# A change to a kernel

A Trainium2 kernel in raw Bass. Each change is traced through the code before it is run; then its result is given, and at the end why.

## The inputs

From the reference program:

~~~python
kernel_name = 'mk_prb_d2_jaxref_r4_e6f30c'
~~~

The reference program's inputs, by name, type and shape:

~~~text
L0_attn_x: float32 [8, 512, 256]
L0_attn_Wq: float32 [256, 1024]
L0_attn_bq: float32 [1024]
L0_attn_Wk: float32 [256, 1024]
L0_attn_bk: float32 [1024]
L0_attn_Wv: float32 [256, 1024]
L0_attn_bv: float32 [1024]
L0_attn_Wo: float32 [1024, 256]
L0_attn_bo: float32 [256]
L0_ffn_weight_int8: int8 [256, 256]
L0_ffn_weight_scale: float32 [256, 1]
L0_ffn_bias: float32 [256]
L1_attn_compare_left: float32 [256, 64]
L1_attn_compare_right: float32 [256, 64]
L1_attn_threshold: float32 [1]
L1_attn_gate_bias: float32 [1]
L1_ffn_W_r: float32 [256, 256]
L1_ffn_W_k: float32 [256, 256]
L1_ffn_W_v: float32 [256, 256]
L1_ffn_mu_r: float32 [256]
L1_ffn_mu_k: float32 [256]
~~~

## The kernel

This version passes the check below. Parts that the changes do not touch are left out, as marked.

~~~python
import concourse.bass as bass
from concourse import mybir
from contextlib import ExitStack
NB = 8
SQ = 512
D = 256
H = 16
L = 64
P = 128
NT = SQ // P
KT = D // P
NP = H // 2
# ... lines 13 to 15 left out
AHEAD = 5
# ... lines 17 to 21 left out
TOFF = [sum(P * (NT - a) for a in range(j)) for j in range(NT + 1)]
# ... lines 23 to 25 left out
HL = L // 2
C_QK = 0
C_V = C_QK + KT * NP * D
C_O = C_V + KT * H * L
C_LR = C_O + NP * D
C_WR = C_LR + KT * 4 * L
# ... lines 32 to 35 left out
def build(nc, x_d, weights_d, w8_d, bqk_d, vec_d, thr_d, gate_d, tab_d, out_d):
    f32, f16, bf16 = mybir.dt.float32, mybir.dt.float16, mybir.dt.bfloat16
# ... lines 38 to 45 left out
    with ctx:
        def sb(name, shape, dt):
            return ctx.enter_context(nc.sbuf_tensor(name, shape, dt))
        def sem(name):
            return ctx.enter_context(nc.semaphore(name))
        x_sb = sb("x_sb", [P, NB * NT, D], f32)
        xs = [[sb(f"xs{c}{u}", [P, KT, SQ], f16) for c in "hl"] for u in range(2)]
        wh = sb("wh", [P, C_END], f16)
        wl = sb("wl", [P, C_END], f16)
# ... lines 55 to 71 left out
        thr = sb("thr", [P, 1], f32)
        gate = sb("gate", [P, 1], f32)
        amax = sb("amax", [P, NB], f32)
        wmax = sb("wmax", [P, NG], f32)
        wall = sb("wall", [P, NG], f32)
        sc = sb("sc", [P, NG], f32)
        inv = sb("inv", [P, NG], f32)
        bvs = sb("bvs", [P, NP], f32)
        xmax1 = sb("xmax1", [P, 1], f32)
        xscale = sb("xscale", [P, 1], f32)
        rscale = sb("rscale", [P, 1], f32)
        sc_vo = sb("sc_vo", [P, 1], f32)
        sc_c = sb("sc_c", [P, 1], f32)
        thr_c = sb("thr_c", [P, 1], f32)
        sc_hr = sb("sc_hr", [P, 1], f32)
        sc_hv = sb("sc_hv", [P, 1], f32)
        omu = sb("omu", [P, 4], f32)
        ARENA = 112 * 1024 // 4
        arena = sb("arena", [P, ARENA], f32)
        def carver():
            at = [0]
            def carve(cols, dt=f32):
                words = (cols * (4 if dt == f32 else 2) + 3) // 4
                a = arena[:, at[0]:at[0] + words]
                at[0] += words
                assert at[0] <= ARENA, at[0]
                return a if dt == f32 else a.bitcast(dt)
            return carve
        scr = nc.dram_tensor("scr", (2, 2, 4, P, SQ), f16).ap()
        mscr = nc.dram_tensor("mscr", (3, 5, P), f32).ap()
        xscr = nc.dram_tensor("xscr", (NB, 2, P, KT, SQ), f16).ap()
        banks = [ctx.enter_context(nc.psum_tensor(f"bank{i}", [P, 512], f32)) for i in range(8)]
        carve = carver()
        t_ec, t_es, t_oc, t_os = (carve(SQ) for _ in range(4))
        r_e, r_o = (carve(SQ) for _ in range(2))
        hi_e, hi_o, lo_e, lo_o = (carve(SQ, f16) for _ in range(4))
        qs = [carve(4 * SQ, f16).rearrange("p (h s) -> p h s", h=4) for _ in range(2)]
        kd = [carve(4 * SQ, f16).rearrange("p (h s) -> p h s", h=4) for _ in range(2)]
        kz = [carve(4 * SQ, f16).rearrange("p (h s) -> p h s", h=4) for _ in range(2)]
        vf = carve(NT * P).rearrange("p (t c) -> p t c", t=NT)
        pr_all = carve(4 * OFF[NT])
# ... lines 113 to 118 stand in the diff
        otl = otl_all.bitcast(f16).rearrange("p (n s) -> p n s", n=NO)
        xqf_all = carve(KT * SQ)
        xqf = xqf_all.rearrange("p (k s) -> p k s", k=KT)
        xq_all = carve(KT * SQ, bf16)
        xq = xq_all.rearrange("p (k s) -> p k s", k=KT)
        fft = carve(2 * D)
        wst_qk = pr_all[:, 0:C_V]
        tabraw = ptf_all[:, 0:2 * SQ].rearrange("p (a s) -> p a s", a=2)
        w8st = ptf_all[:, 2 * SQ:2 * SQ + 2 * KT * D].bitcast(i32)
        wst_v = oth_all[:, 0:C_O - C_V]
        wst_r = carve(C_LR - C_O)
        xn1 = [a[:, C_O - C_V:].rearrange("p (t d) -> p t d", t=NT) for a in (oth_all, otl_all)]
        diag = otl_all[:, 0:4 * P].rearrange("p (a c) -> p a c", a=4)
        def columns_of(a):
            return [a.bitcast(f16)[:, i * KT * SQ:(i + 1) * KT * SQ].rearrange("p (k s) -> p k s", k=KT) for i in range(2)]
        def columns(b):
            if b < 2:
                return [t[:] for t in xs[b]]
            if b == NB - 2:
                return [t.bitcast(f16).rearrange("p (k s) -> p k s", k=KT) for t in (fft, xq_all)]
            return columns_of(oth_all[:, C_O - C_V:] if b == NB - 1 else xqf_all)
        nm = sb("nm", [P, 4, NT], f32)
        sm = sb("sm", [P, 4, NT], f32)
        rc = sb("rc", [P, 4, NT], f32)
        carve = carver()
        xn3 = carve(NT * D).rearrange("p (t d) -> p t d", t=NT)
        xn3h = [carve(NT * D, f16).rearrange("p (t d) -> p t d", t=NT) for _ in range(2)]
        xn3l = [carve(NT * D, f16).rearrange("p (t d) -> p t d", t=NT) for _ in range(2)]
        xf3 = carve(KT * (SQ + 1)).rearrange("p (k s) -> p k s", k=KT)
        xt3h = carve(KT * SQ, f16).rearrange("p (k s) -> p k s", k=KT)
        xt3l = carve(KT * SQ, f16).rearrange("p (k s) -> p k s", k=KT)
        ls3 = carve(SQ, f16)
        rh3 = carve(SQ, f16)
        rl3 = carve(SQ, f16)
        mixt = carve(4 * SQ).rearrange("p (a s) -> p a s", a=4)
        mix = carve(4 * SQ).rearrange("p (a s) -> p a s", a=4)
        mixh = carve(4 * SQ, f16).rearrange("p (a s) -> p a s", a=4)
        mixl = carve(4 * SQ, f16).rearrange("p (a s) -> p a s", a=4)
        pt3h = carve(NT * SQ, f16).rearrange("p (j s) -> p j s", j=NT)
        pt3l = carve(NT * SQ, f16).rearrange("p (j s) -> p j s", j=NT)
        rg = [carve(KT * SQ).rearrange("p (k s) -> p k s", k=KT) for _ in range(2)]
        kr = carve(KT * SQ).rearrange("p (k s) -> p k s", k=KT)
        kk = carve(KT * SQ).rearrange("p (k s) -> p k s", k=KT)
        kkh = carve(KT * SQ, f16).rearrange("p (k s) -> p k s", k=KT)
        kkl = carve(KT * SQ, f16).rearrange("p (k s) -> p k s", k=KT)
# ... lines 164 to 197 left out
        spread_in = sem("spread_in")
        wt_mm = sem("wt_mm")
        gdiag_done = sem("gdiag_done")
        wall_done = sem("wall_done")
        dset = sem("dset")
        qk_hi = sem("qk_hi")
        qk_lo = sem("qk_lo")
        wv_hi = sem("wv_hi")
        wv_lo = sem("wv_lo")
        wo_hi = sem("wo_hi")
        wo_lo = sem("wo_lo")
        wr_hi = sem("wr_hi")
        wr_lo = sem("wr_lo")
        w8_done = sem("w8_done")
        xm_done = sem("xm_done")
        setup_done = sem("setup_done")
        tab_done = sem("tab_done")
        xq_step = sem("xq_step")
        xq_done = sem("xq_done")
        kz_zero = sem("kz_zero")
        e_mm = sem("e_mm")
        o_mm = sem("o_mm")
        te_done = sem("te_done")
        to_done = sem("to_done")
        r0_done = sem("r0_done")
        r1_done = sem("r1_done")
        hie_done = sem("hie_done")
        hio_done = sem("hio_done")
        loe_done = sem("loe_done")
        loo_done = sem("loo_done")
        hie_sent = sem("hie_sent")
        hio_sent = sem("hio_sent")
        loe_sent = sem("loe_sent")
        loo_sent = sem("loo_sent")
        q_in = [sem(f"q_in{u}") for u in range(2)]
        k_in = [sem(f"k_in{u}") for u in range(2)]
        v_mm = sem("v_mm")
        vf_done = sem("vf_done")
        s_done = sem("s_done")
        max_done = sem("max_done")
        exp_done = sem("exp_done")
# ... lines 239 to 244 stand in the diff
        otl_done = sem("otl_done")
        f_mm = sem("f_mm")
        f_done = sem("f_done")
        fb_done = sem("fb_done")
        fx_done = sem("fx_done")
        wo_mm = sem("wo_mm")
        x1_done = sem("x1_done")
        dve_passed = sem("dve_passed")
        pool_passed = sem("pool_passed")
        xn3_done = sem("xn3_done")
        xn3h_done = sem("xn3h_done")
        xn3l_done = sem("xn3l_done")
        tr3_mm = sem("tr3_mm")
        xf3_done = sem("xf3_done")
        xt3h_done = sem("xt3h_done")
        xt3l_done = sem("xt3l_done")
        lr_mm = sem("lr_mm")
        lrh_done = sem("lrh_done")
        lrl_done = sem("lrl_done")
        mixt_done = sem("mixt_done")
        mix_done = sem("mix_done")
        mixh_done = sem("mixh_done")
        mixl_done = sem("mixl_done")
        c_mm = sem("c_mm")
        nb3_step = sem("nb3_step")
        nb3_done = sem("nb3_done")
        exp3_done = sem("exp3_done")
        pm3_done = sem("pm3_done")
        norm3_done = sem("norm3_done")
        pt3_mm = sem("pt3_mm")
        pt3h_done = sem("pt3h_done")
        pt3l_done = sem("pt3l_done")
        av3_mm = sem("av3_mm")
        r_mm = sem("r_mm")
        k_mm = sem("k_mm")
        vv_mm = sem("vv_mm")
        er_done = sem("er_done")
        st3_step = sem("st3_step")
        kr_done = sem("kr_done")
        kk_done = sem("kk_done")
        kkh_done = sem("kkh_done")
# ... lines 286 to 293 left out
        def absent(n):
            return not 0 <= n < NR
        def shared_copies(n):
            return 0 <= n < NB
        def after(engine, s, count):
            if not isinstance(count, int) or count > 0:
                engine.wait_ge(s, count)
# ... lines 301 to 315 left out
        def staged(g):
            if g in (G_Q, G_K):
                return wst_qk.rearrange("p (a q c) -> p a q c", q=4, c=L)[:, :, PAIR[g], :]
# ... lines 319 to 323 left out
        def halves(g):
            a = g - G_Q
            for e in range(2):
                for pp in range(2):
                    src = wst_qk.rearrange("p (kq x) -> p kq x", x=8 * L)[:, :, pp * 4 * L:(pp + 1) * 4 * L]
                    src = src.rearrange("p kq (c i) -> p kq c i", i=L)[:, :, PAIR[g], e * HL:(e + 1) * HL]
                    at = (2 * a + e) * P + pp * L
                    yield src, [w[:, C_QK:C_V].rearrange("p (kq x) -> p kq x", x=8 * L)[:, :, at:at + L]
                                .rearrange("p kq (s i) -> p kq s i", s=2) for w in (wh, wl)]
        def wgroup(w, g):
            if g in (G_Q, G_K):
                return w[:, C_QK:C_V].rearrange("p (a q c) -> p a q c", q=4, c=L)[:, :, PAIR[g], :]
# ... lines 336 to 341 left out
        pj, wo, sx, sy, sz, pt0, pt1, ob = banks
        def two_rows(a):
            return a[:].unsqueeze(1).broadcast_to([P, 2, D])
        def o_bank(f):
            return wo if f < AHEAD else pj
# ... lines 347 to 359 left out
        def _(sp):
# ... lines 361 to 398 left out
            def move_queries(quad, par):
                f = 2 * quad
                after(sp, q_in[par], 64 * (quad // 2))
# ... lines 402 to 405 left out
                after(sp, s_done, 12 * (quad - 1))
                for piece, sent in enumerate((hie_sent, hio_sent, loe_sent, loo_sent)):
# ... lines 408 to 410 left out
            def move_keys(quad, par):
                f = 2 * quad + 1
                after(sp, k_in[par], 96 * (quad // 2))
# ... lines 414 to 417 left out
                after(sp, s_done, 12 * (quad - 1))
                sp.wait_ge(kz_zero, 2)
                for piece, sent in enumerate((hie_sent, hio_sent, loe_sent, loo_sent)):
# ... lines 421 to 423 left out
                    if piece < 2:
                        sp.dma_start(kd[par][at:at + HL], rows).then_inc(k_in[par], 16)
                        sp.dma_start(kd[par][L + at:L + at + HL], rows).then_inc(k_in[par], 16)
# ... lines 427 to 462 left out
        def _(pool):
# ... lines 464 to 476 left out
            for g, by, dsts in ((G_Q, L ** -0.5, (cosq, sinq)), (G_K, 1.0, (cosk, sink))):
                for a, dst in enumerate(dsts):
                    last = pool.tensor_scalar(dst[:], tabraw[:, a], sc[:, g:g + 1], by, ALU.mult, ALU.mult)
                last.then_inc(tab_done, 1)
            def rotate(f):
# ... lines 482 to 485 left out
                after(pool, loe_done, f)
                pool.tensor_tensor(r_e, t_ec, t_os, ALU.subtract).then_inc(r0_done, 1)
                after(pool, loo_done, f)
                pool.tensor_tensor(r_o, t_es, t_oc, ALU.add).then_inc(r1_done, 1)
            def low_e(f):
# ... lines 491 to 493 left out
                after(pool, loe_sent, 16 * f)
                pool.tensor_tensor(lo_e, r_e, hi_e, ALU.subtract).then_inc(loe_done, 1)
            def low_o(f):
# ... lines 497 to 499 left out
                after(pool, loo_sent, 16 * f)
                pool.tensor_tensor(lo_o, r_o, hi_o, ALU.subtract).then_inc(loo_done, 1)
            def normalise(n, h, par):
                if absent(n):
# ... lines 504 to 521 left out
            def ring(n):
                b, r = n // NP - 1, n % NP
                normalise(n, 1, n % 2)
                rotate(n + AHEAD - 1)
                low_e(n + AHEAD - 1)
                low_o(n + AHEAD - 1)
# ... lines 528 to 532 left out
            for n in range(-AHEAD, NR):
# ... lines 534 to 537 left out
            def rows_low(n, par):
# ... lines 539 to 541 left out
                pool.tensor_tensor(xn3l[par], xn3, xn3h[par], ALU.subtract).then_inc(xn3l_done, 1)
# ... lines 543 to 549 left out
            def mix_low(n, a):
# ... lines 551 to 553 left out
                pool.tensor_tensor(mixl[:, a, :], mix[:, a, :], mixh[:, a, :], ALU.subtract).then_inc(mixl_done, 1)
# ... lines 555 to 560 left out
            def key_low(n, k):
# ... lines 562 to 564 left out
                pool.tensor_tensor(kkl[:, k, :], kk[:, k, :], kkh[:, k, :], ALU.subtract).then_inc(kkl_done, 1)
# ... lines 566 to 588 left out
        def _(act):
            act.wait_ge(consts, 6)
            act.activation(nm3[:, 0, 0:1], ident[:, 0:1], ACT.Exp)
            def columns_high(b, k):
# ... lines 593 to 598 left out
                act.activation(columns(b)[0][:, k], src[:], ACT.Copy).then_inc(xth_done, 1)
            def normal_rows(b):
                act.wait_ge(roots_done, 2)
                after(act, amax_done, b - 1)
                after(act, xt1_done, KT * (b - 1))
                for c in range(NT):
                    t = b * NT + c
                    last = act.activation(xn1[b % 2][:, c, :], x_sb[:, t, :], ACT.Identity, bias=nbx[:, t:t + 1], scale=nw3[:, 0, t:t + 1])
                last.then_inc(xn1_done, 1)
            def weights_high(g, done):
                act.activation(wgroup(wh, g), staged(g), ACT.Copy, scale=inv[:, g:g + 1]).then_inc(done, 1)
            act.wait_ge(rows_mm, 1)
            act.activation(fbow[:], ob[:, 0:D], ACT.Copy)
            act.activation(wsxw[:], ob[:, D:2 * D], ACT.Copy).then_inc(fb_done, 1)
            for k in range(KT):
                columns_high(0, k)
            act.wait_ge(setup_done, 1)
            for g in (G_Q, G_K):
                for src, (high, low) in halves(g):
                    act.activation(high, src, ACT.Copy, scale=inv[:, g:g + 1]).then_inc(qk_hi, 1)
            def later_weights(n):
                if n == 1 - AHEAD:
                    act.wait_ge(c_loaded, 16 * 3)
                    act.activation(w8[:], w8st.rearrange("p (k c w) -> p k c w", k=KT, w=2)[:, :, :, 0], ACT.Copy).then_inc(w8_done, 1)
                elif n == 3 - AHEAD:
                    act.wait_ge(setup_done, 2)
                    weights_high(G_V, wv_hi)
                elif n == 5:
                    act.wait_ge(setup_done, 3)
                    weights_high(G_O, wo_hi)
                elif 12 <= n < 12 + NG - G_L:
                    act.wait_ge(setup_done, 4)
                    weights_high(G_L + n - 12, wr_hi)
            def high_e(f):
                if no_phase(f):
                    return
                act.wait_ge(r0_done, f + 1)
                after(act, hie_sent, 16 * f)
                act.activation(hi_e, r_e, ACT.Copy).then_inc(hie_done, 1)
            def high_o(f):
                if no_phase(f):
                    return
                act.wait_ge(r1_done, f + 1)
                after(act, hio_sent, 16 * f)
                act.activation(hi_o, r_o, ACT.Copy).then_inc(hio_done, 1)
            def v_whole(n):
# ... lines 645 to 651 stand in the diff
                slot = 2 * par + h
                for i in tiles:
                    act.wait_ge(max_done, 4 * (2 * n + h) + {1: 1, 0: 3, 2: 3, 3: 4}[i])
                    act.activation(pr[slot][:, OFF[i]:OFF[i + 1]], s_tile[i], ACT.Exp, bias=nm[:, slot, i:i + 1],
                                   accum_out=sm[:, slot, i:i + 1]).then_inc(exp_done, 1)
            def pt_whole(n, j, h=0):
# ... lines 658 to 663 stand in the diff
                    return
                act.wait_ge(av_done, n + 1)
                after(act, wo_mm, freed(n))
                if n == NP:
                    act.wait_ge(x_sent[1], 32 * (NB // 2 - 1))
                act.activation(oth[:, n % NO], ob[:], ACT.Identity, bias=bvs[:, n % NP:n % NP + 1]).then_inc(oth_done, 1)
            def ring(n):
                e, o = (n + 1) % 2, n % 2
                out_high(n - 1)
                exps(n + 1, 0, e, (1,))
                v_whole(n)
                pt_whole(n, 0)
                high_e(n + AHEAD - 1)
# ... lines 677 to 684 stand in the diff
                if 1 <= n < NB:
                    columns_high(n, 1)
                pt_whole(n, 2)
                if shared_copies(n):
                    pt_whole(n, 2, 1)
                exps(n + 1, 1, e, (1, 0, 2))
                pt_whole(n, 3)
                exps(n + 1, 1, e, (3,))
                later_weights(n)
                if 0 <= n < NB - 1:
                    normal_rows(n + 1)
            for n in range(-AHEAD, NR + 1):
                ring(n)
            def rows_high(n, par):
                if absent3(n):
                    return
                act.wait_ge(xn3_done, made(1, n))
                act.wait_ge(av3_mm, made(4, n - 2, 3))
                act.activation(xn3h[par], xn3, ACT.Copy).then_inc(xn3h_done, 1)
            def xt_high(n, k):
                if absent3(n):
                    return
                act.wait_ge(tr3_mm, made(2, n, k))
                act.wait_ge(lr_mm, made(2, n - 1, 1))
                act.activation(xt3h[:, k, :], banks[2 + k][:], ACT.Copy).then_inc(xt3h_done, 1)
            def xt_whole(n, k):
                if absent3(n):
                    return
                act.wait_ge(mix_done, made(4, n - 1, k + 2))
                act.activation(xf3[:, k, 1:SQ + 1], banks[2 + k][:], ACT.Copy).then_inc(xf3_done, 1)
            def side_high(n, s):
                if absent3(n):
                    return
                act.wait_ge(lr_mm, made(2, n, s))
                act.wait_ge(c_mm, made(4, n - 1, 3))
                act.activation((ls3, rh3)[s], banks[2 + s][:], ACT.Copy).then_inc(lrh_done, 1)
            def exp3(n, i, par):
                if absent3(n):
                    return
                act.wait_ge(nb3_done, made(2, n, i // 2))
                act.wait_ge(pt3_mm, made(4, n - 2, 3))
                act.activation(pr3[:, par, i, :], banks[2 + i % 2][:], ACT.Exp, bias=nb3[:, par, i:i + 1], scale=sc_c[:, 0:1],
                               accum_out=sm3[:, par, i:i + 1]).then_inc(exp3_done, 1)
            def pt3_high(n, j):
# ... lines 729 to 732 left out
                act.activation(pt3h[:, j, :], banks[j % 2][:], ACT.Copy).then_inc(pt3h_done, 1)
            def mix_high(n, a):
# ... lines 735 to 738 left out
                act.activation(mixh[:, a, :], mix[:, a, :], ACT.Copy).then_inc(mixh_done, 1)
# ... lines 740 to 756 left out
            def key_high(n, k):
# ... lines 758 to 761 left out
                act.activation(kkh[:, k, :], kk[:, k, :], ACT.Copy).then_inc(kkh_done, 1)
# ... lines 763 to 797 left out
        def _(dve):
# ... lines 799 to 835 left out
            def normal_rows(b, out, done):
                for c in range(NT):
                    last = dve.tensor_scalar(out[:, c, :], x_sb[:, b * NT + c, :],
                                             mv3[:, b * NT + c, 0:1], nw3[:, 0, b * NT + c:b * NT + c + 1],
                                             ALU.subtract, ALU.mult)
# ... lines 841 to 852 left out
            def columns_low(b, k):
                dve.wait_ge(xth_done, KT * b + k + 1)
                src = banks[2 + k] if b == 0 else wo
                dve.tensor_tensor(columns(b)[1][:, k], src[:], columns(b)[0][:, k], ALU.subtract).then_inc(xtl_done, 1)
# ... lines 857 to 859 left out
            def over_partitions(count, turn):
                dve.wait_ge(wt_mm, turn + 1)
                link(dset, dve.tensor_reduce(gmax[0:count], ob[0:count, 0:P], AX.X, ALU.max))
                dve.tensor_scalar(gdiag[0:count, 0:count], ident[0:count, 0:count], gmax[0:count, 0:1], None,
                                  ALU.mult).then_inc(gdiag_done, 1)
            def weight_scale(groups, turn):
                count = groups.stop - groups.start
                if turn < 2:
                    dve.wait_ge(wall_done, turn + 1)
                    link(dset, dve.tensor_scalar(wall[:, groups], ob[:, P:P + count], 2.0 ** -60, None, ALU.max))
# ... lines 870 to 876 left out
            def weights_low(g, hi, done):
                dve.wait_ge(*hi)
                dve.scalar_tensor_tensor(out=wgroup(wl, g), in0=staged(g), scalar=inv[:, g:g + 1], in1=wgroup(wh, g),
                                         op0=ALU.mult, op1=ALU.subtract).then_inc(done, 1)
            def pairs_low(g, e):
                for i, (src, (high, low)) in enumerate(halves(g)):
                    if i // 2 == e:
                        dve.wait_ge(qk_hi, 4 * (g - G_Q) + i + 1)
                        for head in range(2):
                            last = dve.scalar_tensor_tensor(out=low[:, :, head], in0=src[:, :, head], scalar=inv[:, g:g + 1],
                                                            in1=high[:, :, head], op0=ALU.mult, op1=ALU.subtract)
# ... lines 888 to 913 left out
            def early(n):
                if n == -AHEAD:
# ... lines 916 to 920 left out
                elif n == 1 - AHEAD:
# ... lines 922 to 924 left out
                elif n == 2 - AHEAD:
# ... lines 926 to 929 left out
                elif n == 3 - AHEAD:
# ... lines 931 to 976 left out
                link(dset, dve.tensor_reduce(xscale[:], spread[:, 0], AX.X, ALU.max))
                link(dset, dve.tensor_scalar(xscale[:], xscale[:], 1.0 / 127.0, EPS, ALU.mult, ALU.max))
                link(dset, dve.reciprocal(rscale[:], xscale[:]))
                dve.wait_ge(fb_done, 1)
                link(dset, dve.tensor_scalar(wsxw[:], wsxw[:], xscale[:, 0:1], None, ALU.mult))
            def even_terms(f):
                if no_phase(f):
                    return
                odd, quad = f % 2, f // 2 % NQ
                bias, (c, z) = bcol[:, quad, odd, 0:1], ((cosq, sinq), (cosk, sink))[odd]
                dve.wait_ge(e_mm, f + 1)
                if f < 2:
                    dve.wait_ge(tab_done, f + 1)
                after(dve, r0_done, f)
                dve.scalar_tensor_tensor(out=t_ec, in0=pj[:], scalar=bias, in1=c[:], op0=ALU.add, op1=ALU.mult)
                after(dve, r1_done, f)
                dve.scalar_tensor_tensor(out=t_es, in0=pj[:], scalar=bias, in1=z[:], op0=ALU.add, op1=ALU.mult).then_inc(te_done, 1)
            def odd_terms(f):
                if no_phase(f):
                    return
                odd, quad = f % 2, f // 2 % NQ
                bias, (c, z) = bcol[:, quad, odd, 1:2], ((cosq, sinq), (cosk, sink))[odd]
                dve.wait_ge(o_mm, f + 1)
                src = o_bank(f)[:]
                dve.scalar_tensor_tensor(out=t_os, in0=src, scalar=bias, in1=z[:], op0=ALU.add, op1=ALU.mult)
                dve.scalar_tensor_tensor(out=t_oc, in0=src, scalar=bias, in1=c[:], op0=ALU.add, op1=ALU.mult).then_inc(to_done, 1)
            def maxima(n, h, par, tiles):
                if absent(n):
                    return
                slot = 2 * par + h
                for i in tiles:
                    dve.wait_ge(s_done, 3 * (2 * n + h) + S_BANK[i])
                    dve.tensor_reduce(nm[:, slot, i:i + 1], s_tile[i], AX.X, ALU.max, negate=True).then_inc(max_done, 1)
            def inverse(n, h, par):
                if absent(n):
                    return
                slot = 2 * par + h
                dve.wait_ge(exp_done, 4 * (2 * n + h) + 4)
                dve.reciprocal(rc[:, slot, :], sm[:, slot, :]).then_inc(rc_done, 1)
            def pt_whole(n, j):
                if absent(n):
# ... lines 1018 to 1023 stand in the diff
                dve.wait_ge(oth_done, n + 1)
                dve.scalar_tensor_tensor(out=otl[:, n % NO], in0=ob[:], scalar=bvs[:, n % NP:n % NP + 1], in1=oth[:, n % NO],
                                         op0=ALU.add, op1=ALU.subtract).then_inc(otl_done, 1)
            def quantise(b, step):
                if step == 0:
                    after(dve, f_mm, 2 * b)
                    if b == 0:
                        for u in range(2):
                            dve.wait_ge(x_sent[u], 32 * (NB // 2 - 2))
                    dve.tensor_tensor(xqf, xs[b % 2][0][:], xs[b % 2][1][:], ALU.add).then_inc(xq_step, 1)
                elif step == 1:
                    dve.wait_ge(xq_step, 3 * b + 1)
                    dve.tensor_scalar(xqf, xqf, rscale[:, 0:1], 127.0, ALU.mult, ALU.min).then_inc(xq_step, 1)
                elif step == 2:
                    dve.wait_ge(xq_step, 3 * b + 2)
                    dve.tensor_scalar(xqf, xqf, -128.0, MAGIC, ALU.max, ALU.add).then_inc(xq_step, 1)
                else:
                    dve.wait_ge(xq_step, 3 * b + 3)
                    if b == 0:
                        dve.wait_ge(x_sent[0], 32 * (NB // 2 - 1))
                    dve.tensor_scalar(xq, xqf, MAGIC, None, ALU.subtract).then_inc(xq_done, 1)
            def ffn_part(b, h):
                dve.wait_ge(f_mm, 2 * b + h + 1)
                after(dve, fx_done, 2 * b + h)
                dve.tensor_tensor(fft.rearrange("p (t d) -> p t d", t=2), wo[:].rearrange("p (t d) -> p t d", t=2), two_rows(wsxw),
                                  ALU.mult).then_inc(f_done, 1)
            def residual(b, h):
                dve.wait_ge(wo_mm, 16 * b + 8 * h + 8)
                dve.wait_ge(fx_done, 2 * b + h + 1)
                tiles = x_sb[:, b * NT + 2 * h:b * NT + 2 * h + 2, :]
                dve.scalar_tensor_tensor(out=tiles, in0=wo[:].rearrange("p (t d) -> p t d", t=2), scalar=sc_vo[:, 0:1], in1=tiles,
                                         op0=ALU.mult, op1=ALU.add).then_inc(x1_done, 1)
            def row_statistics(b):
                dve.wait_ge(x1_done, 2 * b + 2)
                statistics(b * NT, b + NB)
            def ring(n):
                b, r, e = n // NP, n % NP, (n + 1) % 2
                tail = b >= 1
# ... lines 1062 to 1078 stand in the diff
                    pt_whole(n, 2)
                maxima(n + 1, 1, e, (0, 2, 3))
                pt_whole(n, 3)
                odd_terms(n + AHEAD)
                inverse(n + 1, 1, e)
                if n == NP - 2:
                    quantise(0, 0)
                if n == NP - 1:
                    input_scale()
                    for step in range(1, 4):
                        quantise(0, step)
                elif n >= NP and r >= NP - 4:
                    quantise(b, r - NP + 4)
                early(n)
                first_counts(n)
                if tail and r % 4 == 3:
                    residual(b - 1, r // 4)
                if b >= 2 and r == 1:
                    row_statistics(b - 2)
            for n in range(-AHEAD, NR):
                ring(n)
            out_low(NR - 1)
            row_statistics(NB - 2)
            roots(slice(0, (NB - 1) * NT), 2)
            for h in range(2):
                ffn_part(NB - 1, h)
                residual(NB - 1, h)
            def normalised(n):
                if absent3(n):
                    return
                dve.wait_ge(tr3_mm, made(2, n - 1, 1))
                dve.wait_ge(xn3l_done, made(1, n - 1))
                normal_rows(n, xn3, xn3_done)
            def xt_low3(n, k):
                if absent3(n):
                    return
                dve.wait_ge(xf3_done, made(2, n, k))
                dve.tensor_tensor(xt3l[:, k, :], banks[2 + k][:], xt3h[:, k, :], ALU.subtract).then_inc(xt3l_done, 1)
            def side_low(n, s):
                if absent3(n):
                    return
                dve.wait_ge(lrh_done, made(2, n, s))
                if s == 0:
                    dve.tensor_tensor(ls3[L:P], banks[2][L:P, :], ls3[L:P], ALU.subtract).then_inc(lrl_done, 1)
                else:
                    dve.tensor_tensor(rl3, banks[3][:], rh3, ALU.subtract).then_inc(lrl_done, 1)
# ... lines 1125 to 1143 left out
            def pt3_low(n, j):
# ... lines 1145 to 1147 left out
                dve.tensor_tensor(pt3l[:, j, :], banks[j % 2][:], pt3h[:, j, :], ALU.subtract).then_inc(pt3l_done, 1)
# ... lines 1149 to 1213 left out
        def _(pe):
            pe.wait_ge(consts, 6)
            def columns_of_rows(b, k):
                pe.wait_ge(xn1_done, b + 1)
                after(pe, xtl_done, KT * (b - 1) + KT + k if b else 0)
# ... lines 1219 to 1222 left out
            def maxima_across(src, groups, turn):
                pe.transpose(ob[0:groups.stop - groups.start, 0:P], src[:, groups], ident[:]).then_inc(wt_mm, 1)
            def weight_maxima(groups, turn):
                pe.wait_ge(wmax_done, groups.stop)
                maxima_across(wmax, groups, turn)
            def maxima_down(groups, turn):
                count = groups.stop - groups.start
                pe.wait_ge(gdiag_done, turn + 1)
                pe.matmul(ob[:, P:P + count], ones[0:count, :], gdiag[0:count, 0:count], start=True, stop=True).then_inc(wall_done, 1)
            pe.wait_ge(diag_done, 1)
            pe.wait_ge(ones_set, 1)
            for a in range(2 * KT):
                last = pe.matmul(ob[:, a * P:(a + 1) * P], ones[:], diag[:, a], start=True, stop=True)
            last.then_inc(rows_mm, 1)
            for k in range(KT):
                columns_of_rows(0, k)
            pe.wait_ge(fb_done, 1)
            weight_maxima(slice(G_Q, G_V), 0)
            maxima_down(slice(G_Q, G_V), 0)
            def product(out, pairs, inc):
                for a, (lhs, rhs) in enumerate(pairs):
                    last = pe.matmul(out, lhs, rhs, start=(a == 0), stop=(a == len(pairs) - 1))
                if inc is not None:
                    last.then_inc(inc, 1)
            def quad_block(f, e):
                b, quad, odd = f // (2 * NQ), f // 2 % NQ, f % 2
                hi, lo = xs[b % 2]
                if f < 2:
                    pe.wait_ge(qk_lo, 2 * f + e + 1)
                if f % (2 * NQ) == 0 and e == 0:
                    if b < 2:
                        pe.wait_ge(xtl_done, KT * (b + 1))
                    else:
                        pe.wait_ge(x_in[b % 2], 32 * (b // 2))
                pairs = []
                for k in range(KT):
                    wh_, wl_ = wqk_h[:, k, quad, odd, e], wqk_l[:, k, quad, odd, e]
                    pairs += [(wh_, hi[:, k]), (wh_, lo[:, k]), (wl_, hi[:, k])]
                product((o_bank(f) if e else pj)[:], pairs, (e_mm, o_mm)[e])
            def evens(f):
                if no_phase(f):
# ... lines 1264 to 1269 stand in the diff
                    return
                if f < AHEAD:
                    after(pe, to_done, f)
                else:
                    pe.wait_ge(te_done, f + 1)
                quad_block(f, 1)
            def v(n):
                if absent(n):
                    return
                b, p = n // NP, n % NP
# ... lines 1280 to 1285 stand in the diff
                    pe.wait_ge(wv_lo, 1)
                for c in range(NT):
                    pairs = []
                    for k in range(KT):
                        xh_, xl_ = hi[:, k, c * P:(c + 1) * P], lo[:, k, c * P:(c + 1) * P]
                        wh_, wl_ = wv_h[:, k, p, :], wv_l[:, k, p, :]
                        pairs += [(xh_, wh_), (xh_, wl_), (xl_, wh_)]
                    product(pj[:, c * P:(c + 1) * P], pairs, v_mm if c == NT - 1 else None)
            def scores(n, h, tiles):
                if absent(n):
                    return
                g = 2 * n + h
                par, hh = n // 2 % 2, n % 2 * 2 + h
                if h == 0 and tiles[0] == 1 and hh == 0:
                    pe.wait_ge(q_in[par], 64 * (n // 4 + 1))
                    pe.wait_ge(k_in[par], 96 * (n // 4 + 1))
                after(pe, exp_done, 4 * g - 4 + {1: 1, 0: 3, 3: 4}[tiles[0]])
                for i in tiles:
                    out, q = s_tile[i], qs[par][:, hh, i * P:(i + 1) * P]
                    pe.matmul(out, q, kd[par][:, hh, 0:(i + 1) * P], start=True, stop=False)
                    pe.matmul(out, q, kz[par][:, hh, 0:(i + 1) * P], start=False, stop=False)
                    last = pe.matmul(out[:, i * P:(i + 1) * P], identb[:], maskb[:], start=False, stop=True)
                last.then_inc(s_done, 1)
            def pt(n, j, h, par):
                if absent(n):
                    return
                if j == 0:
                    pe.wait_ge(norm_done, 2 * n + h + 1)
                after(pe, ptf_done[h], 4 * n + j)
                for i in range(j, NT):
                    last = pe.transpose(banks[5 + h][:, (i - j) * P:(i - j + 1) * P],
                                        pr[2 * par + h][:, OFF[i] + j * P:OFF[i] + (j + 1) * P], ident[:])
                last.then_inc(pt_done[h], 1)
            def av(n):
# ... lines 1320 to 1332 stand in the diff
                if b == 0 and h == 0 and pairs[0] == 0:
                    pe.wait_ge(wo_lo, 1)
                for p in pairs:
                    slot = (NP * b + p) % NO
                    pe.wait_ge(otl_done, NP * b + p + 1)
                    if p == 0:
                        pe.wait_ge(f_done, 2 * b + h + 1)
                    for t in range(2):
                        rows = slice((2 * h + t) * P, (2 * h + t + 1) * P)
                        for a, (o, w) in enumerate(((oth, wo_h), (oth, wo_l), (otl, wo_h))):
                            last = pe.matmul(bank[:, t * D:(t + 1) * D], o[:, slot, rows], w[:, p, :],
                                             start=(p == 0 and a == 0 and t == 0), stop=(p == NP - 1 and a == 2 and t == 1),
                                             skip_group_check=True)
                    last.then_inc(wo_mm, 1)
            def ffn(b, h, bank):
                pe.wait_ge(xq_done, b + 1)
                after(pe, x1_done, 2 * b + h)
                if b == 0 and h == 0:
                    pe.wait_ge(w8_done, 1)
                    pe.wait_ge(xtl_done, KT * NB)
                for t in range(2):
                    rows = slice((2 * h + t) * P, (2 * h + t + 1) * P)
                    product(bank[:, t * D:(t + 1) * D], [(xq[:, k, rows], w8[:, k, :]) for k in range(KT)],
                            f_mm if t == 1 else None)
            def ring(n):
                b, r, o, e = n // NP - 1, n % NP, n % 2, (n + 1) % 2
                scores(n + 1, 0, (1,))
                v(n)
                pt(n, 0, 0, o)
                scores(n + 1, 0, (0, 2))
                if b >= 0:
                    if r % 4 == 0:
                        ffn(b, r // 4, wo)
                    else:
                        attended(b, r // 4, (2 * (r % 4),), wo)
                if 1 <= n < NB:
                    columns_of_rows(n, 0)
# ... lines 1370 to 1382 stand in the diff
                    columns_of_rows(n, 1)
                pt(n, 2, 0, o)
                pt(n, 2, 1, o)
                scores(n + 1, 1, (0, 2))
                pt(n, 3, 0, o)
                scores(n + 1, 1, (3,))
                pt(n, 3, 1, o)
                odds(n + AHEAD)
                av(n)
            for n in range(-AHEAD, NR):
                ring(n)
            for h in range(2):
                ffn(NB - 1, h, wo)
                attended(NB - 1, h, range(NP), wo)
            def ffn3(w_at, hi, lo, c):
                wh_, wl_ = ffn_w(wh, w_at), ffn_w(wl, w_at)
                cols = slice(c * P, (c + 1) * P)
                return [q for k in range(KT) for q in ((wh_[:, k, cols], hi(k)), (wh_[:, k, cols], lo(k)),
                                                       (wl_[:, k, cols], hi(k)))]
            def bank_free(users):
                for s, per, n, k in users:
                    if not absent3(n):
                        pe.wait_ge(s, made(per, n, k))
                        return
            def turn(n, k, *users):
                if absent3(n):
                    return
                pe.wait_ge(xn3_done, made(1, n))
                bank_free(users)
                for c in range(NT):
                    last = pe.transpose(banks[2 + k][:, c * P:(c + 1) * P], xn3[:, c, k * P:(k + 1) * P], ident[:])
                last.then_inc(tr3_mm, 1)
            def sides(n, s, *users):
                if absent3(n):
                    return
                pe.wait_ge(xt3l_done, made(2, n, 1))
                bank_free(users)
                pairs = []
                for k in range(KT):
                    a, z = lr_h[:, k, s, :], lr_l[:, k, s, :]
                    pairs += [(a, xt3h[:, k, :]), (a, xt3l[:, k, :]), (z, xt3h[:, k, :])]
                product(banks[2 + s][:], pairs, lr_mm)
# ... lines 1425 to 1458 left out
            def av3(n, j, par):
# ... lines 1460 to 1465 left out
                for c in range(KT):
                    cols = slice(c * P, (c + 1) * P)
                    for a, (vv, pp) in enumerate(((xn3h[par], pt3h), (xn3l[par], pt3h), (xn3h[par], pt3l))):
                        last = pe.matmul(banks[4 + c][:], vv[:, j, cols], pp[:, j, :], start=(j == 0 and a == 0),
# ... lines 1470 to 1517 left out
def rotation_tables():
    import numpy as np
    half = L // 2
    freq = (np.float32(1.0) / np.float32(10000.0) ** (np.float32(2.0) * np.arange(half, dtype=np.float32) / np.float32(L)))
# ... lines 1522 to 1524 left out
def kernel(**inputs):
# ... lines 1526 to 1531 left out
    def paired(q, k):
        q, k = (np.swapaxes(w.reshape(-1, NP, 2, L // 2, 2), -1, -2).reshape(-1, NP, 2, L) for w in (q, k))
        return np.stack([k[:, :, 0], q[:, :, 0], q[:, :, 1], k[:, :, 1]], axis=2).reshape(-1, NP * 4 * L)
# ... lines 1535 to 1554 left out
~~~

## The check

Each version is built for the chip and then run in the instruction-level simulator with its race detector on. The run must end, and the outputs must be finite and agree with the reference within bounds. A version can fail by a data race, a semaphore race, a deadlock, NaN or inf, wrong values, a read of memory that it has not written, or a refusal by the build. The simulator fills memory that was never written with NaN and refuses most reads of bytes that still belong to an earlier tile.

## Change 1, to the kernel above

~~~diff
--- before.py
+++ after.py
@@ -113,6 +113,10 @@
         pr = [pr_all[:, i * OFF[NT]:(i + 1) * OFF[NT]] for i in range(4)]
         ptf_all = carve(2 * TOFF[NT])
         ptf = [ptf_all[:, i * TOFF[NT]:(i + 1) * TOFF[NT]] for i in range(2)]
+        pth0 = [t[:, 0:SQ // 2].bitcast(f16) for t in ptf]
+        ptl0 = [t[:, SQ // 2:SQ].bitcast(f16) for t in ptf]
+        vh0 = vf[:, 0].bitcast(f16)[:, 0:P]
+        vl0 = vf[:, 0].bitcast(f16)[:, P:2 * P]
         oth_all = carve(NO * SQ // 2)
         otl_all = carve(NO * SQ // 2)
         oth = oth_all.bitcast(f16).rearrange("p (n s) -> p n s", n=NO)
@@ -239,6 +243,9 @@
         rc_done = sem("rc_done")
         norm_done = sem("norm_done")
         pt_done = [sem(f"pt_done{h}") for h in range(2)]
+        pth_done = [sem(f"pth_done{h}") for h in range(2)]
+        vh_done = sem("vh_done")
+        vl_done = sem("vl_done")
         ptf_done = [sem(f"ptf_done{h}") for h in range(2)]
         av_done = sem("av_done")
         oth_done = sem("oth_done")
@@ -645,7 +652,8 @@
                 if absent(n):
                     return
                 act.wait_ge(v_mm, n + 1)
-                act.activation(vf.rearrange("p t c -> p (t c)"), pj[:], ACT.Copy).then_inc(vf_done, 1)
+                act.activation(vh0, pj[:, 0:P], ACT.Copy).then_inc(vh_done, 1)
+                act.activation(vf[:, 1:].rearrange("p t c -> p (t c)"), pj[:, P:], ACT.Copy).then_inc(vf_done, 1)
             def exps(n, h, par, tiles):
                 if absent(n):
                     return
@@ -658,6 +666,9 @@
                 if absent(n):
                     return
                 act.wait_ge(pt_done[h], 4 * n + j + 1)
+                if j == 0:
+                    act.activation(pth0[h], (pt0, pt1)[h][:], ACT.Copy).then_inc(pth_done[h], 1)
+                    return
                 act.activation(ptf[h][:, TOFF[j]:TOFF[j + 1]], (pt0, pt1)[h][:, 0:P * (NT - j)], ACT.Copy).then_inc(ptf_done[h], 1)
             def out_high(n):
                 if absent(n):
@@ -677,8 +688,7 @@
                 exps(n + 1, 0, e, (0, 2))
                 if 1 <= n < NB:
                     columns_high(n, 0)
-                if shared_copies(n):
-                    pt_whole(n, 0, 1)
+                pt_whole(n, 0, 1)
                 high_o(n + AHEAD - 1)
                 pt_whole(n, 1)
                 exps(n + 1, 0, e, (3,))
@@ -1018,6 +1028,16 @@
                     return
                 dve.wait_ge(pt_done[1], 4 * n + j + 1)
                 dve.tensor_copy(ptf[1][:, TOFF[j]:TOFF[j + 1]], pt1[:, 0:P * (NT - j)]).then_inc(ptf_done[1], 1)
+            def pt_low(n, h):
+                if absent(n):
+                    return
+                dve.wait_ge(pth_done[h], n + 1)
+                dve.tensor_tensor(ptl0[h], (pt0, pt1)[h][:], pth0[h], ALU.subtract).then_inc(ptf_done[h], 1)
+            def v_low(n):
+                if absent(n):
+                    return
+                dve.wait_ge(vh_done, n + 1)
+                dve.tensor_tensor(vl0, pj[:, 0:P], vh0, ALU.subtract).then_inc(vl_done, 1)
             def out_low(n):
                 if absent(n):
                     return
@@ -1062,17 +1082,18 @@
                 maxima(n + 1, 0, e, (1,))
                 out_low(n - 1)
                 maxima(n + 1, 0, e, (0, 2))
-                if not shared_copies(n):
-                    pt_whole(n, 0)
+                v_low(n)
+                pt_low(n, 0)
                 if tail and r % 4 == 0:
                     ffn_part(b - 1, r // 4)
                 maxima(n + 1, 0, e, (3,))
                 if 1 <= n < NB:
                     columns_low(n, 0)
-                pt_whole(n, 1)
+                pt_low(n, 1)
                 even_terms(n + AHEAD)
                 inverse(n + 1, 0, e)
                 maxima(n + 1, 1, e, (1,))
+                pt_whole(n, 1)
                 if 1 <= n < NB:
                     columns_low(n, 1)
                 if not shared_copies(n):
@@ -1264,6 +1285,7 @@
                     return
                 after(pe, te_done if f < AHEAD else to_done, f)
                 after(pe, vf_done, f - AHEAD + 1)
+                after(pe, vl_done, f - AHEAD + 1)
                 quad_block(f, 0)
             def odds(f):
                 if no_phase(f):
@@ -1280,6 +1302,7 @@
                 hi, lo = xs[b % 2]
                 if no_phase(n + AHEAD - 1):
                     after(pe, vf_done, n)
+                    after(pe, vl_done, n)
                 else:
                     pe.wait_ge(to_done, n + AHEAD)
                 if n == 0:
@@ -1320,13 +1343,18 @@
                 if absent(n):
                     return
                 pe.wait_ge(vf_done, n + 1)
+                pe.wait_ge(vl_done, n + 1)
                 after(pe, otl_done, n)
                 for j in range(NT):
                     for h in range(2):
                         pe.wait_ge(ptf_done[h], 4 * n + j + 1)
-                    for h in range(2):
+                    for a, (vv, pp) in enumerate(((vh0, pth0), (vl0, pth0), (vh0, ptl0)) if j == 0 else ()):
+                        for h in range(2):
+                            pe.matmul(ob[h * L:(h + 1) * L, :], vv[:, h * L:(h + 1) * L], pp[h], start=(a == 0), stop=False,
+                                      skip_group_check=True)
+                    for h in range(2 if j > 0 else 0):
                         last = pe.matmul(ob[h * L:(h + 1) * L, j * P:SQ], vf[:, j, h * L:(h + 1) * L],
-                                         ptf[h][:, TOFF[j]:TOFF[j + 1]], start=(j == 0), stop=(j == NT - 1),
+                                         ptf[h][:, TOFF[j]:TOFF[j + 1]], start=False, stop=(j == NT - 1),
                                          skip_group_check=True)
                 last.then_inc(av_done, 1)
             def attended(b, h, pairs, bank):
@@ -1370,13 +1398,13 @@
                 pt(n, 0, 1, o)
                 scores(n + 1, 0, (3,))
                 pt(n, 1, 0, o)
-                pt(n, 1, 1, o)
                 evens(n + AHEAD)
                 if n == 1 - AHEAD:
                     weight_maxima(slice(G_V, G_O), 1)
                 if n == 2 - AHEAD:
                     maxima_down(slice(G_V, G_O), 1)
                 scores(n + 1, 1, (1,))
+                pt(n, 1, 1, o)
                 if b >= 0:
                     attended(b, r // 4, (0, 1) if r % 4 == 0 else (2 * (r % 4) + 1,), wo)
                 if 1 <= n < NB:
~~~

### Trace

1. Hunks in order.
 - Views: `pth0`, `ptl0` over `ptf[h]` words 0:256 and 256:512; `vh0`, `vl0` over `vf[:, 0]`.
 - Semaphores: `pth_done[0..1]`, `vh_done`, `vl_done`.
 - ACT `v_whole`: one read of `pj` becomes two, `pj[:, 0:P]` with `vh_done` and `pj[:, P:]` with `vf_done`.
 - ACT `pt_whole` at j = 0: writes `pth0[h]`, increments `pth_done[h]`, returns.
 - ACT ring: `pt_whole(n, 0, 1)` for every n.
 - DVE: new `pt_low` (banks pt0/pt1, `ptf_done[h]`) and `v_low` (bank pj, `vl_done`).
 - DVE ring: `v_low`, `pt_low(n, 0)`, `pt_low(n, 1)` added; `pt_whole(n, 1)` later.
 - PE `evens`, `v`, `av`: waits on `vl_done`; the j = 0 product in `av` becomes three f16 products per head.
 - PE ring: `pt(n, 1, 1)` moves behind `scores(n + 1, 1, (1,))`.

2. Shapes. NT = 4, so TOFF = 0, 512, 896, 1152, 1280. `t[:, 0:256].bitcast(f16)` is 512 elements, `t[:, 256:512]` another 512; together exactly words 0:TOFF[1], so `ptf[h][:, 512:896]` for j = 1 is untouched. `vf[:, 0]` is 128 words, 256 f16, split at 128. `vf[:, 1:]` is 3 * 128 = 384 columns, equal to `pj[:, P:]`. No new arena space is carved.

3. `av` at j = 0. Operands are `vv[:, h*L:(h+1)*L]` (128 by 64) and `pp[h]` (128 by 512), both f16, output `ob[h*L:(h+1)*L, :]`, one bank. `start=(a == 0)` for h = 0 clears quadrants 0 and 1, for h = 1 quadrants 2 and 3; neither clears the other's bits. The Trainium skill's zero region is bank times written quadrants, so this holds. Later j accumulate with `start=False` into columns already set; j = 3 has `stop=True`. `last` is assigned at j = 3. The sum is hi*hi + lo*hi + hi*lo, dropping only lo*lo, the same split used in `quad_block`. Numbers are sound.

4. Does `ptf_done[h]` still mean what its waiters take it to mean? For h = 0: j = 0 by DVE, j = 1..3 by ACT. At n = 0: `pt(0,0,0)` raises pt_done[0] to 1; ACT writes pth0, pth_done[0] = 1; DVE subtracts, ptf_done[0] = 1; `pt(0,1,0)` waits for 1, then pt_done[0] = 2, ACT makes ptf_done[0] = 2, and so on to 4. `pt(1,0,0)` waits for 4. At n = 3 the chain runs 12, 13, 14, 15, 16. Each increment is separated from the next by a PE wait, so no wait can be met by a different increment. For h = 1 the engines differ, the chain is the same. `pth_done[h]` has one incrementer and one waiter, `n + 1`. Closed.

5. Is pt0/pt1 read by two engines at once? ACT's read ends before `pth_done`; DVE waits on it; ACT next touches that bank only after another `pt_done`, which needs DVE's `ptf_done`. PE's overwrite by `pt(n,1,h)` waits for `4n+1`. Closed by `after(pe, ptf_done[h], 4 * n + j)`.

6. Overwrite of `pth0`, `ptl0`, `vh0`, `vl0` while `av(n-1)` reads them. ACT writes pth0 after `pt_done[h] >= 4n+1`, from a transpose issued after `av(n-1)`; the skill's TensorE page states that matmuls complete in program order. `v_mm >= n+1` likewise lies after `av(n-1)`. DVE's writes follow through `pth_done`/`vh_done`. The first read of each in `av(0)` has waits `vf_done`, `vl_done`, `ptf_done`; `vf_done` comes from ACT after vh0 on the same engine and `vl_done` itself implies `vh_done`. Closed.

7. Deadlock from the moved `pt(n, 1, 1)`? PE: pt(n,0,1), scores (3,), pt(n,1,0), evens, scores(n+1,1,(1,)), pt(n,1,1). DVE: maxima (3,), pt_low(n,1), even_terms, inverse, maxima(n+1,1,(1,)), pt_whole(n,1). Each DVE wait on PE is for an instruction at or before the matching point. `inverse(n+1,0)` needs exp tile 3, behind ACT's `pt_whole(n,1)`, which needs `pt(n,1,0)`, which needs `pt_low(n,0)`, earlier on DVE. `scores(n+1,1,(1,))` needs the exp of tile 1 from the start of ACT's ring. `evens` needs `vl_done = n+1`, from `v_low(n)` near the top of DVE's ring. `pt(n,2,1)` needs ptf_done[1] = 4n+2, from `pt_whole(n,1)`, before it nothing that waits for `pt(n,2,1)`. No cycle at n = 0, 3 or NR-1. At negative n the new functions return.

8. Bank pj. Writers in the ring: `v(n)` and `quad_block`. Readers now: ACT `pj[:, 0:P]` then `.then_inc(vh_done, 1)`; ACT `pj[:, P:]` then `.then_inc(vf_done, 1)`; DVE `pj[:, 0:P]` after `dve.wait_ge(vh_done, n + 1)`. PE rewrites pj in `evens` only after both `vf_done` and `vl_done`; that side is closed.

9. What orders ACT's second read against DVE's read? At n = 0: v_mm = 1, ACT reads columns 0:128, vh_done = 1. From that moment ACT starts columns 128:512 (384 elements per partition) and DVE may start `v_low(0)` on columns 0:128. Both touch bank pj on all four quadrants. `v_low` never waits on `vf_done`. The columns are disjoint, but the skill's PSUM page says two different engines on one bank and quadrant collide, ScalarE read with VectorE read included, disjoint columns included, with error 1004 and wrong data.

10. Does an earlier DVE wait imply vf_done = n+1? Before `v_low(n)` in the ring stand maxima(n+1,0,(1,)), out_low(n-1), maxima(n+1,0,(0,2)). The last waits for `scores(n+1,0,(0,2))`, whose PE wait is `exp_done >= 4(2n+2)-4+3 = 8n+7`, an exp of step (n, 1) in ACT's ring n-1, before `v_whole(n)`. `pt(n,0,0)` in front of it waits `norm_done` and `ptf_done[0] >= 4n`, also older. `out_low(n-1)` waits `oth_done >= n`, from `out_high(n-1)`, before `v_whole(n)` on ACT. None gives vf_done. `pt_low(n, 0)` would give it through `pth_done`, since ACT's `pt_whole(n, 0)` stands behind `v_whole(n)`, but it comes after `v_low(n)`.

11. Could timing hide it? Scores and two reductions often delay DVE beyond ACT's 384-column read, but no semaphore forces that. The printed code elsewhere keeps ACT and DVE reads of one bank apart: `exps` for tile 0 waits `max_done` 3, and `xt_low3` waits `xf3_done`, ACT's second read of the bank, although its operand `xt3h` has its own semaphore `xt3h_done`. That shows this pairing is guarded deliberately.

12. Weighing. Numbers, counters, overwrites and queue order close. The one open access is DVE's read of pj in `v_low` beside ACT's `pj[:, P:]`, repeated for every n from 0. If ordering is judged by semaphores, the forecast is a PSUM bank conflict at the first trip; the remaining doubt is whether two reads in disjoint columns are reported when the schedule happens to separate them.

Verdict before the run: it fails with a data race (chance of passing: 29 in 100).

### Result

The version failed with a data race.

~~~text
PsumBankConflict: PSUM bank conflict (core 0): DVE READ(bank0) and the earlier Activation READ(bank0) both use PSUM bank 0, partitions 0-31, and nothing orders them: the earlier instruction is Activation instruction #34 and engine DVE is only synchronized with Activation instructions through #33.
Prior Instruction I-3454 : ACT Activation out=[dt.float32@arena_set+10368:[[28672, 128], [1, 384]]] in=[dt.float32@bank0_set+128:[[512, 128], [1, 384]], 0, 1, 0] func=ActivationFunctionType.Copy  update:S[vf_done]++1
Current Instruction I-6898 : DVE TensorTensor wait:S[vh_done]>=1 out=[dt.float16@arena_set+20608:[[57344, 128], [1, 128]]] in=[dt.float32@bank0_set:[[512, 128], [1, 128]], dt.float16@arena_set+20480:[[57344, 128], [1, 128]]] op=AluOpType.subtract  update:S[vl_done]++1
~~~

## Trying a fix

Steps 9 and 10 found it: the earlier instruction, Activation #34, is the `vf_done` copy of `pj[:, P:]`, while `v_low` waits on `vh_done` only, which is #33. `v_low` has to wait for `vf_done` as well before it reads bank 0.

~~~diff
--- before.py
+++ after.py
@@ -1038,4 +1038,5 @@
                     return
                 dve.wait_ge(vh_done, n + 1)
+                dve.wait_ge(vf_done, n + 1)
                 dve.tensor_tensor(vl0, pj[:, 0:P], vh0, ALU.subtract).then_inc(vl_done, 1)
             def out_low(n):
~~~

Both ScalarE reads of `pj` now end before `v_low` reads it, for every n. The new wait adds no cycle: `vf_done` follows `vh_done` directly on ACT and waits for nothing more. PE cannot cause the next `vf_done` increment before `to_done` or `vl_done`, both behind this wait. The banks under `pt_low` are read whole before `pth_done`. What remains is a fault hidden behind this first stop, in left-out lines or in the f16 values. Chance of passing: 88 in 100.

The patched version passed the check.

The run confirms that ordering `v_low` behind ACT's second read clears the reported conflict and that nothing else then fails the check; it was not run on a chip. The patch cures the fault and keeps the change. It gives up the overlap of `v_low` with the 384-column copy. Moving `v_low(n)` behind `pt_low(n, 0)` is another place to mend, by step 10, but was not run.

## Why change 1 failed

The rule is that ScalarE and VectorE accesses to one PSUM bank and quadrant need an order between them, reads against reads included; it comes from the Trainium skill's PSUM page. Before the change, ACT took V out of `pj` in one read and DVE did not read that result. DVE's `even_terms` came only after PE had waited for `vf_done`.

A chip would be exposed too. The skill's PSUM page reports that a ScalarE read beside a VectorE read of one bank and quadrant, disjoint columns included, raises `PSUM_COLLISION` and mostly returns wrong data. Whether the two overlap in time in this kernel was not tried on a chip.

The trace in hindsight. The forecast of a failure was right. Steps 9 and 10 decided it: the first names the two reads, the second finds no earlier DVE wait that orders them. One step is incomplete: step 8's list of the readers of `pj` leaves out DVE's `even_terms` (`in0=pj[:]`) and `odd_terms` (through `o_bank(f)`, which is `pj` from f = AHEAD on). That omission does not touch the verdict, since the open pair lies between `v_whole` and `v_low`. In step 11, "guarded deliberately" is an inference about intent; the printed waits show only that the reads are ordered. The result settles the doubt in steps 11 and 12: the checker reports two reads of disjoint columns when nothing orders them, at the first trip (`S[vh_done]>=1`). The patched version passed with that pair ordered, so the numbers, counters and queue order that step 12 calls closed raised no further fault in the check.

To carry over. When one ACT read of a PSUM bank is split in two with a semaphore on the first part, check that each DVE access to that bank is ordered, in one direction or the other, against every ACT read of it in the same quadrants, since ACT and DVE accesses collide by bank and quadrant even on disjoint columns.
